# A change to a kernel

A Trainium2 kernel in raw Bass. Each change is traced through the code before it is run; then its result is given, and at the end why.

## The inputs

From the reference program:

~~~python
kernel_name = 'mk_macaron_d2_jaxref_r8_f7df9a'
~~~

The reference program's inputs, by name, type and shape:

~~~text
L0_attn_x: float32 [2, 1024, 256]
L0_attn_ln1_g: float32 [256]
L0_attn_ln1_b: float32 [256]
L0_attn_ln2_g: float32 [256]
L0_attn_ln2_b: float32 [256]
L0_attn_tm_decay: float32 [256]
L0_attn_tm_first: float32 [256]
L0_attn_tm_mk: float32 [1, 1, 256]
L0_attn_tm_mv: float32 [1, 1, 256]
L0_attn_tm_mr: float32 [1, 1, 256]
L0_attn_Wk: float32 [256, 256]
L0_attn_Wv: float32 [256, 256]
L0_attn_Wr: float32 [256, 256]
L0_attn_Wo: float32 [256, 256]
L0_attn_cm_mk: float32 [1, 1, 256]
L0_attn_cm_mr: float32 [1, 1, 256]
L0_attn_Wkey: float32 [1024, 256]
L0_attn_Wval: float32 [256, 1024]
L0_attn_Wcr: float32 [256, 256]
L0_ffn_gate_w: float32 [256, 8]
L0_ffn_w_gate: float32 [8, 256, 176]
L0_ffn_w_up: float32 [8, 256, 176]
L0_ffn_w_down: float32 [8, 176, 256]
L0_ffn_sw_gate: float32 [256, 352]
L0_ffn_sw_up: float32 [256, 352]
L0_ffn_sw_down: float32 [352, 256]
L1_attn_W_in: float32 [768, 256]
L1_attn_b_in: float32 [768]
L1_attn_W_out: float32 [256, 256]
L1_attn_b_out: float32 [256]
L1_ffn_gate_w: float32 [256, 32]
L1_ffn_wg: float32 [32, 256, 96]
L1_ffn_wu: float32 [32, 256, 96]
L1_ffn_wd: float32 [32, 96, 256]
L1_ffn_sg: float32 [256, 192]
L1_ffn_su: float32 [256, 192]
L1_ffn_sd: float32 [192, 256]
~~~

## The kernel

This version passes the check below. Parts that the changes do not touch are left out, as marked.

~~~python
import math
from contextlib import ExitStack
import concourse.bass as bass
from concourse import mybir
F32 = mybir.dt.float32
F32R = mybir.dt.float32r
I32 = mybir.dt.int32
ACT = mybir.ActivationFunctionType
ALU = mybir.AluOpType
AX = mybir.AxisListType
P = 128
D = 256
KD = D // P
BATCH, SEQ = 2, 1024
NTOK = BATCH * SEQ
BT = 512
NB = NTOK // BT
NT = BT // P
TT = NTOK // P
ST = SEQ // P
# ... lines 21 to 25 left out
LAG = 2
# ... lines 27 to 39 left out
LY = [Layer(8, 2, 176, 2), Layer(32, 6, 96, 1)]
# ... lines 41 to 43 left out
SH0, SH1 = 3, 2
# ... lines 45 to 47 left out
HID = 8
SQW = KD * D
VEC = ["ln1_g", "ln1_b", "ln2_g", "ln2_b", "tm_first", "tm_mk", "tm_mv", "tm_mr", "cm_mk", "cm_mr"]
VCOL = {n: KD * i for i, n in enumerate(VEC)}
# ... lines 52 to 61 left out
def chunk_table():
    table, runs, group, prods = [], {}, [0], [0]
    def add(key, kind, f, b, n, banks):
        first = len(table)
        for c in range(n):
            if kind != "c":
                prods[0] += 1
            table.append(Chunk(len(table), kind, f, b, c, n, banks[c % len(banks)], group[0], prods[0]))
        runs[key] = (table[first:], group[0])
# ... lines 71 to 82 stand in the diff
            add(("s", f, b), "s1", f, b, SH1, (2,) if f == 2 else (2, 6))
    return table, runs
# ... lines 85 to 94 stand in the diff
        size = 4
        for n in shape[1:]:
            size *= n
        if at is None:
            at = place[0]
            place[0] += 32 * -(-size // 32)
        return nc.alloc_sbuf_tensor_at(name, shape, dt, offset=at)
    def area(at):
        upto = [at]
        def inside(name, shape, dt):
            n = 4 * math.prod(shape[1:])
# ... lines 106 to 109 left out
    with ExitStack() as ctx:
# ... lines 111 to 126 left out
        mask = sb("mask", [P, NT, 32], F32R)
# ... lines 128 to 147 left out
        XT = sb("XT", [P, TT, D], F32)
        xnt = sb("xnt", [P, TT, D], F32)
        w_at = place[0]
        W0S = sb("W0S", [P, SH0 * 2 * CW0], F32R)
        WSQ = sb("WSQ", [P, 5 * SQW], F32)
        WH = sb("WH", [P, HID * 2 * SQW], F32R)
# ... lines 154 to 178 left out
        XA = inside("XA", [P, 2, NT, D], F32)
# ... lines 180 to 235 left out
        ps = ctx.enter_context(nc.psum_tensor("ps", [P, 8, BT], F32))
        YB, A_BANK, B_BANK = 0, 4, 6
# ... lines 238 to 243 left out
        def up_bank(f, q):
            return A_BANK if twofold(f, q) and q % 2 else TGU
        def down_bank(f, q):
            if f < 2:
                return TY
            return A_BANK + 1 if twofold(f, q) and q % 2 else 3
        S_of = {"s0": S0, "c": S0, "s1": S1}
        HL_of = {"s0": HL0, "c": HL0, "s1": HL1}
        def halves(ch):
            if ch.kind == "s0":
# ... lines 254 to 269 left out
        def tiles_of(b):
            return slice(b * NT, (b + 1) * NT)
        consts_in, consts_ready, raw_in = sem("consts_in"), sem("consts_ready"), sem("raw_in")
        x_landed = [sem(f"x_landed{b}") for b in range(NB)]
        raw_landed = [sem(f"raw_landed{i}") for i in range(SH0)]
# ... lines 275 to 280 left out
        g_used, out_sent, dv = sem("g_used"), sem("out_sent"), sem("dv")
        class NormSems:
            def __init__(self, name):
                self.var, self.inv, self.scale = sem(name + "_var"), sem(name + "_inv"), sem(name + "_scale")
                self.rows, self.turned = sem(name + "_rows"), sem(name + "_turned")
                self.hi, self.lo = sem(name + "_hi"), sem(name + "_lo")
        F_NORM = [NormSems(f"nf{f}") for f in range(4)]
        T1_NORM, T2_NORM, AT_NORM = NormSems("nt1"), NormSems("nt2"), NormSems("nat")
        class RouteSems:
            def __init__(self):
                self.logits = sem("rt_logits")
                self.zed = sem("rt_zed")
                self.score = sem("rt_score")
                self.mask = sem("rt_mask")
                self.ranked = sem("rt_ranked")
                self.slots = sem("rt_slots")
# ... lines 297 to 300 left out
        class ChunkSems:
            def __init__(self):
                self.gu = sem("ck_gu")
                self.silu = sem("ck_silu")
                self.prod = sem("ck_prod")
# ... lines 306 to 308 left out
                self.sum = sem("ck_sum")
        class TileSems:
            def __init__(self):
# ... lines 312 to 314 left out
                self.silu = sem("tl_silu")
# ... lines 316 to 369 left out
        RT, CK, TL, A0, A1 = RouteSems(), ChunkSems(), TileSems(), Mix0Sems(), AttnSems()
# ... lines 371 to 382 left out
        def _(sp):
# ... lines 384 to 386 left out
            for b in range(NB):
                sp.dma_start(XT[:, tiles_of(b), :], x_blocks[b]).then_inc(x_landed[b], 16)
# ... lines 389 to 395 left out
            rows, left = NTOK, LY[0].ROWS
            while left:
                n = min(rows, left)
# ... lines 399 to 430 left out
            sp.wait_ge(CK.gu, RUN["c", 3][0][-1].i + 1)
            sp.wait_ge(CK.gu, RUN["s", 1, 1][0][-1].i + 1)
            sp.wait_ge(F_NORM[1].lo, 2)
            sp.wait_ge(RT.logits, 4 + 2)
            sp.dma_start(W0E[:], w0e).then_inc(w0e_in, 16)
            sp.wait_ge(CK.sum, GROUP["c", 3] + 1)
            def next_weights(i):
                if i == 1:
                    sp.wait_ge(CK.sum, GROUP["s", 1, 3] + 1)
                    sp.wait_ge(RT.logits, 4 + 4)
# ... lines 441 to 448 left out
            def attention_weights(i):
                if i == 3:
                    sp.wait_ge(CK.sum, GROUP["s", 2, 3] + 1)
# ... lines 452 to 454 left out
            sp.wait_ge(CK.sum, GROUP["s", 3, 3] + 1)
            tiles(3)
            for t in range(TT):
                sp.wait_ge(g_used, GATHER0[3] + (t + 1) * LY[1].K)
                sp.dma_start(out[t * P:(t + 1) * P], XT[:, t, :]).then_inc(out_sent, 16)
            sp.wait_ge(out_sent, 16 * TT)
        @block.gpsimd
        def _(pool):
# ... lines 463 to 473 left out
            def inverse(norm, b):
                pool.wait_ge(norm.var, b + 1)
                power(rs[:, 1, tiles_of(b)], rs[:, 0, tiles_of(b)], NT).then_inc(norm.inv, 1)
# ... lines 477 to 480 left out
            def scatter_tile(f, t):
# ... lines 482 to 485 left out
                if t % NT == 0:
                    pool.wait_ge(RT.slots, NB * f + b + 1)
                    pool.wait_ge(F_NORM[f].rows, NT * (b + 1))
                for k in range(ly.K):
                    nc.gpsimd.indirect_dma_start(xd[f // 2][:, :], bass.IndirectOffsetOnAxis(ap=slot_of[:, t, k:k + 1], axis=0),
                                                 xnt[:, t, :], None).then_inc(scattered[f], 16)
            def scatter(f, b):
                for t in range(b * NT, (b + 1) * NT):
                    scatter_tile(f, t)
# ... lines 495 to 504 left out
            inverse(F_NORM[0], 0)
            inverse(F_NORM[0], 1)
            shared_weights(0)
            inverse(F_NORM[0], 2)
            shared_weights(1)
            inverse(F_NORM[0], 3)
            shared_weights(2)
            for b in range(NB):
                scatter(0, b)
            pool.wait_ge(wa_in, 16 * HID)
# ... lines 515 to 523 left out
            for s in range(STAGES):
                b1, b2, n, r = s, s - 1, s - 3, s - 4
                if 0 <= b2 < NB:
                    inverse(T2_NORM, b2)
# ... lines 528 to 532 left out
                if 0 <= n < NB:
                    inverse(F_NORM[1], n)
                if 0 <= b2 < NB:
                    pool.wait_ge(A0.aff2, b2 + 1)
                    if b1 < NB:
                        pool.wait_ge(A0.mv, b1 + 1)
                    else:
                        pool.wait_ge(A0.crm, b2)
                    difference(b2, 1, A0.dl2)
                    pool.wait_ge(T2_NORM.rows, NT * (b2 + 1))
                    pool.wait_ge(A0.xa, b2 + 1)
                    nc.gpsimd.tensor_tensor(XT[:, tiles_of(b2), :], XT[:, tiles_of(b2), :], XA[:, b2 % 2], ALU.add).then_inc(A0.xx, 1)
                if b1 + 1 < NB:
# ... lines 546 to 551 stand in the diff
                    inverse(F_NORM[2], t // NT)
            scatter_tile(2, 0)
            gather(1, 10)
            scatter_tile(2, 1)
            gather(1, 11)
            gather(1, 12)
            scatter_tile(2, 2)
            for t in range(13, TT):
                gather(1, t)
            for t in range(3, TT):
                scatter_tile(2, t)
            for t in range(TT):
                gather(2, t)
                if t in (5, 9, 13):
                    inverse(AT_NORM, (t - 5) // 4)
            for b in range(NB):
                scatter(3, b)
# ... lines 569 to 571 left out
        def _(pe):
            mm = nc.tensor.matmul
            def turn(norm, b, src, bank):
                pe.wait_ge(norm.rows, NT * (b + 1))
                for k in range(KD):
                    for a in range(NT):
                        last = nc.tensor.transpose(ps[:, bank + k, a * P:(a + 1) * P], src[:, b * NT + a, k * P:(k + 1) * P], ident[:, :])
                last.then_inc(norm.turned, 1)
            def logits(f, b, bank):
                ly = LAYER[f]
                pe.wait_ge(F_NORM[f].lo, b + 1)
                for a in range(NT):
                    terms = [(x, g, k) for x, g in ((0, 0), (0, 1), (1, 0)) for k in range(KD)]
                    for i, (x, g, k) in enumerate(terms):
                        last = mm(ps[:, bank, a * ly.E:(a + 1) * ly.E], XH[f, b][:, x, k, a * P:(a + 1) * P], gsplit[f // 2][:, g, k, :],
                                  start=(i == 0), stop=(i == len(terms) - 1))
                last.then_inc(RT.logits, 1)
            def rank(f, b, bank):
                E = LAYER[f].E
                pe.wait_ge(RT.mask, NB * f + b + 1)
                now, nxt = prefix[b % 2], prefix[(b + 1) % 2]
                ranks = ps[:, bank, 0:NT * E].rearrange("p (t e) -> p t e", t=NT)
                mm(ranks, tri[:, :], mask[:, :, 0:E], start=True, stop=False)
                mm(ranks, ones, now[:, :, 0:E], start=False, stop=True)
                half = lambda n: half_page[:, :].broadcast_to([P, n])
                upto = ps[:, bank, NT * E:(2 * NT - 1) * E].rearrange("p (t e) -> p t e", t=NT - 1)
                mm(upto, ones, now[:, 1:NT, 0:E], start=True, stop=False)
                mm(ps[:, bank, NT * E:(2 * NT - 1) * E], ones, half((NT - 1) * E), start=False, stop=True)
                mm(ps[:, bank, (2 * NT - 1) * E:2 * NT * E], ones, nxt[:, 0, 0:E], start=True, stop=False)
                mm(ps[:, bank, (2 * NT - 1) * E:2 * NT * E], ones, half(E), start=False, stop=True).then_inc(RT.ranked, 1)
# ... lines 602 to 604 left out
            def gate_up(ch, ahead):
# ... lines 606 to 610 left out
                else:
                    if ch.first:
                        pe.wait_ge(w_ready, SPLIT0 if ch.kind == "s0" else SPLIT2)
                    pe.wait_ge(F_NORM[ch.f].lo, ch.b + 1)
                    x = XH[ch.f, ch.b]
                for old in ahead:
                    if old.kind == "c":
                        pe.wait_ge(CK.silu, old.i + 1)
                    else:
                        pe.wait_ge(CK.prod, old.prods)
                gate, up, _ = halves(ch)
                for u, w in enumerate((gate, up)):
# ... lines 623 to 625 left out
                    for i, (l, r) in enumerate(terms):
                        last = mm(ps[0:ch.H, ch.bank + u, :], l, r, start=(i == 0), stop=(i == len(terms) - 1))
                last.then_inc(CK.gu, 1)
            def down(ch):
                if ch.first:
                    pe.wait_ge(CK.sum, ch.group)
                    for h in range(2):
                        mm(ps[:, YB + h, :], one[64:P, 0:1].broadcast_to([64, P]), tri[64:P, 0:64].unsqueeze(1).broadcast_to([64, 8, 64]), start=True, stop=False)
                pe.wait_ge(CK.lo, ch.i + 1)
                w = halves(ch)[2]
                for a in range(NT):
                    for i, (ph, pw) in enumerate(((0, 0), (0, 1), (1, 0))):
                        last = mm(ps[:, YB + a // 2, (a % 2) * D:(a % 2 + 1) * D], HL_of[ch.kind][0:ch.H, ph, ch.i % 2, a * P:(a + 1) * P], w[pw],
                                  start=False, stop=(ch.last and i == 2 and a % 2 == 1))
                last.then_inc(CK.down, 1)
# ... lines 641 to 646 left out
            def shared(f, b):
                chunks = RUN["s", f, b][0]
                for i, ch in enumerate(chunks):
# ... lines 650 to 738 left out
            def first_prepare():
                chunks = [ch for b in range(NB) for ch in RUN["s", 0, b][0]]
                def turned(b):
                    if b:
                        pe.wait_ge(F_NORM[0].hi, b)
                    turn(F_NORM[0], b, xnt, B_BANK)
                def first_logits(b):
                    pe.wait_ge(F_NORM[0].hi, b + 1)
                    if b:
                        pe.wait_ge(RT.zed, b)
                    E = LY[0].E
                    x = XP[b]
                    for a in range(NT):
                        for k in range(KD):
                            last = mm(ps[:, A_BANK, a * E:(a + 1) * E], x[:, k, a * P:(a + 1) * P], graw[0][:, k, :], start=(k == 0), stop=(k == KD - 1))
                    last.then_inc(RT.logits, 1)
                def ranked(b):
                    if b:
                        pe.wait_ge(RT.slots, b)
                    rank(0, b, A_BANK + 1)
                def chunk(k):
                    if k == SH0:
                        pe.wait_ge(RT.zed, NB)
                        pe.wait_ge(RT.slots, NB)
# ... lines 763 to 779 left out
                for k in range(2, len(chunks)):
                    chunk(k)
                    if k == 5:
                        expert_row(0, B_BANK)
                for ch in chunks[-2:]:
                    down(ch)
            def route_turn(b):
                if b:
                    pe.wait_ge(RT.score, NB * 2 + b)
                turn(F_NORM[2], b, xnt, TURN2)
            def route_logits(b):
# ... lines 791 to 795 left out
                last.then_inc(RT.logits, 1)
            def route_rank(b):
                if b:
                    pe.wait_ge(RT.slots, NB * 2 + b)
                rank(2, b, ROUTE)
# ... lines 801 to 808 left out
            def prepare2():
# ... lines 810 to 819 left out
                pe.wait_ge(RT.slots, NB * 2 + NB)
                expert_row(2, A_BANK)
            def project(b, i, src, done, ready):
                pe.wait_ge(ready, b + 1)
                for m in range(KD):
                    for k in range(KD):
                        last = mm(ps[:, A_BANK + m, :], square(i, k, m * P, P), src[:, k, :], start=(k == 0), stop=(k == KD - 1))
# ... lines 827 to 834 left out
            def mixing():
                stream = []
                def step(ch):
                    gate_up(ch, taken_over(ch))
                    stream.append(ch)
                def lagging(lag):
                    while len(stream) > lag:
                        down(stream.pop(0))
                for s in range(STAGES):
                    b1, b2, n, r = s, s - 1, s - 3, s - 4
                    chunks = stage_chunks(s)
                    t1, t2, nn, rr = b1 < NB, 0 <= b2 < NB, 0 <= n < NB, 0 <= r < NB
                    for j in range(max(8, len(chunks))):
                        if j < len(chunks):
                            step(chunks[j])
                        if j == 0 and t1:
# ... lines 851 to 853 left out
                                pe.wait_ge(A0.xa, b1)
                            turn(T1_NORM, b1, xnt, A_BANK)
                        if j == 1 and t2:
                            if b2 > 0:
                                pe.wait_ge(A0.sr, b2)
                            turn(T2_NORM, b2, xnt, B_BANK)
                        if j == 3 and t1:
                            pe.wait_ge(A0.aff1, b1 + 1)
                            project(b1, WK, M[0], A0.pk, A0.mk)
# ... lines 863 to 870 stand in the diff
                            pe.wait_ge(A0.kw, b1 + 1)
                            project(b1, WR, M[1], A0.pr, A0.mr)
                        if j == 5 and nn:
                            if rr:
                                pe.wait_ge(RT.slots, NB + r + 1)
                            if t2:
                                pe.wait_ge(A0.aff2, b2 + 1)
                            pe.wait_ge(A0.sr, min(b2, NB))
                            turn(F_NORM[1], n, xnt, B_BANK)
                        if j == 5 and t1:
                            pe.wait_ge(A0.sg, b1 + 1)
                            project(b1, WV, M[0], A0.pv, A0.mv)
                        if j == 6 and nn:
                            logits(1, n, B_BANK)
                        if j == 6 and t1:
                            to_rows(b1, WO, M[1], A0.po, A0.wm, A_BANK)
                        if j == 7 and t2:
                            if nn:
                                pe.wait_ge(RT.zed, NB + n + 1)
                            else:
# ... lines 891 to 897 stand in the diff
                    g = 2 * s + j
                    bank = n % 4
                    if n >= 4:
                        A1.used(pe, s, n - 4)
                    elif s:
                        pe.wait_ge(A1.add, n + 1)
                    else:
                        pe.wait_ge((TL.xT, TL.hid, TL.hT, TL.y)[n], PAIR0[3])
                    if name == "ss":
                        pe.wait_ge(A1.squares, g + 1)
# ... lines 908 to 910 left out
                    elif name == "rn":
# ... lines 912 to 933 left out
            def logits_of(b):
                pe.wait_ge(F_NORM[3].hi, b + 1)
                E = LY[1].E
                if b:
                    pe.wait_ge(RT.score, NB * 3 + b)
                for a in range(NT):
                    for k in range(KD):
                        last = mm(ps[:, A_BANK + 1, a * E:(a + 1) * E], X32[:, k, a * P:(a + 1) * P], graw[1][:, k, :], start=(k == 0), stop=(k == KD - 1))
                last.then_inc(RT.logits, 1)
            def next_turn(b):
                if b:
                    pe.wait_ge(F_NORM[3].lo, b)
                turn(F_NORM[3], b, xnt, B_BANK)
            def next_rank(b):
                if b:
                    pe.wait_ge(RT.slots, NB * 3 + b)
                rank(3, b, A_BANK)
            def first_turns(i):
                if i == 44:
                    turn(AT_NORM, 0, xnt, B_BANK)
                if i == 55:
                    pe.wait_ge(AT_NORM.hi, 1)
                    turn(AT_NORM, 1, xnt, B_BANK)
            def window():
# ... lines 958 to 960 left out
                turn(AT_NORM, 2, xnt, B_BANK)
# ... lines 962 to 973 left out
                turn(AT_NORM, 3, xnt, B_BANK)
# ... lines 975 to 986 left out
                pe.wait_ge(RT.slots, NB * 3 + NB)
                expert_row(3, A_BANK)
# ... lines 989 to 991 left out
            pe.wait_ge(CK.sum, GROUP["s", 0, 3] + 1)
# ... lines 993 to 995 left out
            pe.wait_ge(RT.slots, NB + NB)
            expert_row(1, A_BANK)
            pe.wait_ge(CK.sum, GROUP["s", 1, 3] + 1)
# ... lines 999 to 1001 left out
            pe.wait_ge(CK.sum, GROUP["s", 2, 3] + 1)
            tiles(2, first_turns)
            window()
            pe.wait_ge(CK.sum, GROUP["s", 3, 3] + 1)
            tiles(3)
        @block.scalar
        def _(act):
# ... lines 1009 to 1012 left out
            def rows(norm, b, src):
                act.wait_ge(norm.scale, b + 1)
                for a in range(NT):
                    t = b * NT + a
                    fn(xnt[:, t, :], src[:, a, :], ACT.Identity, bias=rs[:, 2, t:t + 1], scale=rs[:, 1, t:t + 1]).then_inc(norm.rows, 1)
            def high(f, b, bank):
                act.wait_ge(F_NORM[f].turned, b + 1)
                fn(XH[f, b][:, 0], ps[:, bank:bank + 2, :], ACT.Copy).then_inc(F_NORM[f].hi, 1)
            def score(f, b, bank):
                E = LAYER[f].E
                if f < 2:
                    act.wait_ge(RT.zed, NB * f + b + 1)
                    fn(sc[:, tiles_of(b), 0:E], sc[:, tiles_of(b), 0:E], ACT.Exp).then_inc(RT.score, 1)
                else:
                    act.wait_ge(RT.logits, NB * f + b + 1)
                    fn(sc[:, tiles_of(b), 0:E], ps[:, bank, 0:NT * E].rearrange("p (t e) -> p t e", t=NT), ACT.Sigmoid).then_inc(RT.score, 1)
            def silu(ch):
                act.wait_ge(CK.gu, ch.i + 1)
                if ch.i >= 2:
                    act.wait_ge(CK.lo, ch.i - 1)
                fn(S_of[ch.kind][0:ch.H, ch.i % 2, :], ps[0:ch.H, ch.bank, :], ACT.Silu).then_inc(CK.silu, 1)
            def hidden(ch):
                if ch.kind == "c":
                    act.wait_ge(CK.silu, ch.i + 1)
                else:
                    act.wait_ge(CK.prod, ch.prods)
                if ch.i >= 2:
                    act.wait_ge(CK.down, ch.i - 1)
                fn(HL_of[ch.kind][0:ch.H, 0, ch.i % 2, :], S_of[ch.kind][0:ch.H, ch.i % 2, :], ACT.Copy).then_inc(CK.hi, 1)
            def shared(f, b):
                chunks = RUN["s", f, b][0]
                for i, ch in enumerate(chunks):
                    silu(ch)
                    if i:
                        hidden(chunks[i - 1])
                hidden(chunks[-1])
            def first_prepare():
                chunks = [ch for b in range(NB) for ch in RUN["s", 0, b][0]]
                def normed(b):
                    rows(F_NORM[0], b, XT[:, tiles_of(b), :])
                def plain(b):
                    act.wait_ge(F_NORM[0].turned, b + 1)
                    fn(XP[b][:, :, :], ps[:, B_BANK:B_BANK + 2, :], ACT.Copy).then_inc(F_NORM[0].hi, 1)
# ... lines 1056 to 1058 left out
                def chunk(k):
                    silu(chunks[k])
                    if k:
                        hidden(chunks[k - 1])
# ... lines 1063 to 1066 left out
                score(0, 0, A_BANK)
                plain(1)
                normed(3)
                score(0, 1, A_BANK)
                plain(2)
                split_high(0)
                score(0, 2, A_BANK)
                plain(3)
                split_high(1)
                score(0, 3, A_BANK)
# ... lines 1077 to 1082 left out
                hidden(chunks[-1])
            def routed_rows(b):
                rows(F_NORM[2], b, XT[:, tiles_of(b), :])
# ... lines 1086 to 1088 left out
            def route_split(b):
                act.wait_ge(F_NORM[2].hi, b + 1)
                if b >= 2:
                    act.wait_ge(CK.gu, RUN["s", 2, b - 2][0][-1].i + 1)
# ... lines 1093 to 1096 left out
            def route_beside(i):
                if i in (12, 16):
                    routed_rows(i // 4 - 3)
                if i in (13, 17):
                    score(2, i // 4 - 3, TURN2)
            def prepare2():
# ... lines 1103 to 1105 left out
                score(2, 2, TURN2)
# ... lines 1107 to 1115 left out
                score(2, 3, TURN2)
# ... lines 1117 to 1121 left out
            def tiles(f, beside=None, between=None):
# ... lines 1123 to 1137 left out
                def gate(q):
# ... lines 1139 to 1147 left out
                    fn(hid[:, q % 2, 0:m, 0:ly.H], src, ACT.Silu).then_inc(TL.silu, 1)
# ... lines 1149 to 1165 left out
            def lead_rows(b):
# ... lines 1167 to 1169 left out
                for a in range(NT):
                    t = b * NT + a
                    fn(XA[:, b % 2, a, :], XT[:, t, :], ACT.Identity, bias=lead[:, 4, a:a + 1], scale=lead[:, 2, a:a + 1])
                    fn(xnt[:, t, :], XT[:, t, :], ACT.Identity, bias=lead[:, 5, a:a + 1], scale=lead[:, 3, a:a + 1]).then_inc(T1_NORM.rows, 1)
# ... lines 1174 to 1185 left out
            def mixing():
                stream = []
                sent_upto(act, PAIR0[1])
                lead_rows(0)
                for s in range(STAGES):
                    b1, b2, n, r = s, s - 1, s - 3, s - 4
                    chunks = stage_chunks(s)
                    t1, t2, nn, rr = b1 < NB, 0 <= b2 < NB, 0 <= n < NB, 0 <= r < NB
                    for j in range(max(8, len(chunks))):
                        if j < len(chunks):
                            silu(chunks[j])
                        if stream:
                            hidden(stream.pop(0))
                        if j < len(chunks):
                            stream.append(chunks[j])
                        if j == 0 and 0 <= b2 - 1 < NB:
                            act.wait_ge(A0.psr, b2)
                            if b2 - 1 >= 2:
                                act.wait_ge(CK.sum, GROUP["c", b2 - 3] + 1)
                            fn(SR[:, (b2 - 1) % 2].rearrange("p a d -> p (a d)"), ps[:, B_BANK:B_BANK + 2, :].rearrange("p a n -> p (a n)"),
                               ACT.Tanh, scale=0.5).then_inc(A0.sr, 1)
                        if j == 0 and rr:
                            score(1, r, B_BANK)
                        if j == 0 and t2:
                            rows(T2_NORM, b2, XA[:, b2 % 2])
                        if j == 1 and t1:
                            affine(T1_NORM, b1, 0, "ln1_g", "ln1_b", A_BANK, A0.mv, A0.aff1)
                        if j == 2 and t2:
                            affine(T2_NORM, b2, 1, "ln2_g", "ln2_b", B_BANK, A0.crm, A0.aff2)
                        if j == 3 and t1:
# ... lines 1216 to 1218 left out
                            for k in range(KD):
                                last = fn(KW[:, k, :], ps[:, A_BANK + k, :], ACT.Identity, bias=col("tm_first", k))
                            last.then_inc(A0.kw, 1)
                        if j == 3 and nn:
                            rows(F_NORM[1], n, XT[:, tiles_of(n), :])
                        if j == 4 and t1:
                            act.wait_ge(A0.pr, b1 + 1)
                            fn(SG[:, :, :], ps[:, A_BANK:A_BANK + 2, :], ACT.Tanh, scale=0.5).then_inc(A0.sg, 1)
                            act.wait_ge(A0.narg, b1 + 1)
                            fn(KW[:, :, :], Tm[:, :, :], ACT.Exp, scale=-1.0)
                            fn(Tm[:, :, :], Tm[:, :, :], ACT.Exp).then_inc(A0.ex, 1)
                        if j == 5 and t2:
                            act.wait_ge(A0.ckm, b2 + 1)
                            if b2 >= 2:
                                act.wait_ge(CK.gu, RUN["c", b2 - 2][0][-1].i + 1)
                            fn(OPC[b2 % 2][:, 0], M[2][:, :, :], ACT.Copy).then_inc(T2_NORM.hi, 1)
                        if j == 5 and nn:
# ... lines 1236 to 1241 stand in the diff
                act.wait_ge(AT_NORM.turned, b + 1)
                if b >= 2:
                    A1.ready(act, b - 2, "v2")
                fn(XF[:, b % 2], ps[:, bank:bank + 2, :], ACT.Copy).then_inc(AT_NORM.hi, 1)
            def first_turns(i):
                if i == 40:
                    rows(AT_NORM, 0, XT[:, tiles_of(0), :])
                if i == 46:
                    flipped(0, B_BANK)
                if i == 52:
                    rows(AT_NORM, 1, XT[:, tiles_of(1), :])
                if i == 57:
                    flipped(1, B_BANK)
# ... lines 1255 to 1272 left out
            def plain(b):
                act.wait_ge(F_NORM[3].turned, b + 1)
                if b:
                    act.wait_ge(RT.logits, NB * 3 + b)
                fn(X32[:, :, :], ps[:, B_BANK:B_BANK + 2, :], ACT.Copy).then_inc(F_NORM[3].hi, 1)
            def split_high(b):
                fn(XH[3, b][:, 0], ps[:, B_BANK:B_BANK + 2, :], ACT.Copy).then_inc(RT.zed, 1)
            def route_rows(b):
                std(F_NORM[3], b)
                rows(F_NORM[3], b, XT[:, tiles_of(b), :])
            def window():
                rows(AT_NORM, 2, XT[:, tiles_of(2), :])
                keys(0)
                keys(1)
                flipped(2, B_BANK)
                std(AT_NORM, 3)
                std(F_NORM[3], 0)
                rows(F_NORM[3], 0, XT[:, tiles_of(0), :])
# ... lines 1291 to 1293 left out
                score(3, 0, A_BANK + 1)
                rows(F_NORM[3], 1, XT[:, tiles_of(1), :])
                plain(1)
                split_high(1)
                rows(AT_NORM, 3, XT[:, tiles_of(3), :])
                keys(2)
                score(3, 1, A_BANK + 1)
                flipped(3, B_BANK)
                keys(3)
                std(F_NORM[3], 2)
                rows(F_NORM[3], 2, XT[:, tiles_of(2), :])
# ... lines 1305 to 1307 left out
                rows(F_NORM[3], 3, XT[:, tiles_of(3), :])
                score(3, 2, A_BANK + 1)
                plain(3)
                split_high(3)
                score(3, 3, A_BANK + 1)
# ... lines 1313 to 1324 left out
        def _(dve):
# ... lines 1326 to 1344 left out
            def stats(norm, b, src):
                moments(b, src)
                ts(rs[:, 0, tiles_of(b)], mv[:, tiles_of(b), 1], EPS, None, ALU.add).then_inc(norm.var, 1)
            def offsets(norm, b, root=False):
                dve.wait_ge(norm.inv, b + 1)
                if root:
                    st.do(nc.vector.reciprocal(rs[:, 1, tiles_of(b)], rs[:, 3, tiles_of(b)]))
                    st.sync()
                stt(rs[:, 2, tiles_of(b)], mv[:, tiles_of(b), 0], -1.0, rs[:, 1, tiles_of(b)], ALU.mult, ALU.mult).then_inc(norm.scale, 1)
            def lead_stats(b):
                if b:
                    dve.wait_ge(T1_NORM.rows, NT * b)
                moments(b, XT[:, tiles_of(b), :])
# ... lines 1358 to 1370 left out
            def low(f, b, bank):
                dve.wait_ge(F_NORM[f].hi, b + 1)
                tt(XH[f, b][:, 1], ps[:, bank:bank + 2, :], XH[f, b][:, 0].bitcast(F32), ALU.subtract).then_inc(F_NORM[f].lo, 1)
            def zed(f, b, bank):
                E = LAYER[f].E
                logit = ps[:, bank, 0:NT * E].rearrange("p (t e) -> p t e", t=NT)
                dve.wait_ge(RT.logits, NB * f + b + 1)
                st.do(nc.vector.tensor_reduce(smax[:, :], logit, AX.X, ALU.max))
                st.sync()
                tt(sc[:, tiles_of(b), 0:E], logit, smax[:, :].unsqueeze(2).broadcast_to([P, NT, E]), ALU.subtract).then_inc(RT.zed, 1)
            def chosen(f, b):
                ly = LAYER[f]
                E, K, W8 = ly.E, ly.K, ly.E + 8
                t0 = b * NT
                dve.wait_ge(RT.score, NB * f + b + 1)
                nc.vector.memset(idle[:, 0:1], 0.0)
                for a in range(NT):
                    last = nc.vector.max(t8[:, a, :], sc[:, t0 + a, 0:W8])
                st.do(last)
                st.sync()
                if f < 2:
                    st.do(nc.vector.tensor_reduce(tot[:, 0, tiles_of(b)], sc[:, tiles_of(b), 0:E], AX.X, ALU.add))
                else:
                    st.do(nc.vector.tensor_reduce(tot[:, 0, tiles_of(b)], t8[:, :, 0:K], AX.X, ALU.add))
                    st.sync()
                    st.do(ts(tot[:, 0, tiles_of(b)], tot[:, 0, tiles_of(b)], 1e-20, None, ALU.add))
                st.do(nc.vector.memset(t8[:, :, K:8], -1.0))
                st.sync()
                st.do(nc.vector.reciprocal(tot[:, 1, tiles_of(b)], tot[:, 0, tiles_of(b)]))
                nc.vector.memset(idle[:, 0:1], 0.0)
                for a in range(NT):
                    last = nc.vector.match_replace(rest[:, a, 0:W8], t8[:, a, :], sc[:, t0 + a, 0:W8], -2.0)
                st.do(last)
                st.sync()
                if b or f:
                    dve.wait_ge(RT.ranked, NB * f + b)
                now, nxt, couple = prefix[b % 2], prefix[(b + 1) % 2], pick[:, 0:2, :]
                f32 = lambda v: v.bitcast(F32)
                if b == 0:
                    st.do(nc.vector.memset(f32(now[:, 0, 0:E]), 0.0))
                st.do(ts(mask[:, :, 0:E], rest[:, :, 0:E], -2.0, None, ALU.is_equal))
                st.sync()
                st.do(tt(now[:, 1, 0:E], f32(now[:, 0, 0:E]), f32(mask[:, 0, 0:E]), ALU.add))
                st.do(tt(couple[:, :, 0:E], f32(mask[:, 0:NT:2, 0:E]), f32(mask[:, 1:NT:2, 0:E]), ALU.add))
                st.sync()
                st.do(tt(now[:, 2, 0:E], f32(now[:, 0, 0:E]), couple[:, 0, 0:E], ALU.add))
                st.do(tt(couple[:, 1, 0:E], couple[:, 0, 0:E], couple[:, 1, 0:E], ALU.add))
                st.sync()
                tt(now[:, 3, 0:E], f32(now[:, 2, 0:E]), f32(mask[:, 2, 0:E]), ALU.add)
                tt(nxt[:, 0, 0:E], f32(now[:, 0, 0:E]), couple[:, 1, 0:E], ALU.add).then_inc(RT.mask, 1)
            def slots(f, b, bank):
# ... lines 1422 to 1431 left out
                rank, total = ps[:, bank, 0:n], ps[:, bank, n:2 * n]
# ... lines 1433 to 1472 left out
                ts(slot_of[:, tiles_of(b), :], v8[:, tiles_of(b), :], -1.0, BIG, ALU.mult, ALU.add).then_inc(RT.slots, 1)
# ... lines 1474 to 1514 left out
            def prod(ch):
                if ch.kind == "c":
                    return
                dve.wait_ge(CK.silu, ch.i + 1)
                rows = S_of[ch.kind][0:ch.H, ch.i % 2, :]
                tt(rows, rows, ps[0:ch.H, ch.bank + 1, :], ALU.mult).then_inc(CK.prod, 1)
            def low_hidden(ch):
                dve.wait_ge(CK.hi, ch.i + 1)
                hl = HL_of[ch.kind]
                tt(hl[0:ch.H, 1, ch.i % 2, :], S_of[ch.kind][0:ch.H, ch.i % 2, :], hl[0:ch.H, 0, ch.i % 2, :].bitcast(F32), ALU.subtract).then_inc(CK.lo, 1)
            def finish(ch):
                rows = XT[:, tiles_of(ch.b), :].rearrange("p a d -> p (a d)")
                sums = ps[:, YB:YB + 2, :].rearrange("p a n -> p (a n)")
                dve.wait_ge(CK.down, ch.i + 1)
                if ch.kind == "c":
# ... lines 1530 to 1534 left out
                    stt(rows, gate, 0.5, rows, ALU.mult, ALU.add).then_inc(CK.sum, 1)
                else:
                    stt(rows, sums, 0.5, rows, ALU.mult, ALU.add).then_inc(CK.sum, 1)
# ... lines 1538 to 1545 left out
            def gathered(f, m):
                t, k, n = gather_of(f, m)
                if m % LAYER[f].NG == 0:
                    dve.wait_ge(RT.wt, NB * f + t // NT + 1)
                    dve.wait_ge(CK.sum, GROUP["s", f, t // NT] + 1)
# ... lines 1551 to 1553 left out
                stt(XT[:, t, :], G[:, n % G_RING, :], wt[:, t, k:k + 1], XT[:, t, :], ALU.mult, ALU.add).then_inc(g_used, 1)
# ... lines 1555 to 1557 left out
            def tiles(f, per_pair, after, beside=None, ahead=None, between=None):
# ... lines 1559 to 1562 left out
                def gated(q):
                    dve.wait_ge(TL.silu, q + 1)
# ... lines 1565 to 1571 left out
                def rows(q):
                    dve.wait_ge(TL.down, q + 1)
                    if q >= Y_RING:
                        dve.wait_ge(TL.sent[q % Y_RING], 16 * (q // Y_RING))
                    m = ly.tiles_in(q - q0)
                    copy(yo[:, q % Y_RING, 0:m].rearrange("p a d -> p (a d)"), ps[:, down_bank(f, q), 0:m * D]).then_inc(TL.y, 1)
# ... lines 1578 to 1601 left out
            def first_prepare():
                chunks = [ch for b in range(NB) for ch in RUN["s", 0, b][0]]
                def first_stats(b):
                    dve.wait_ge(x_landed[b], 16)
                    stats(F_NORM[0], b, XT[:, tiles_of(b), :])
                def split_low(b):
                    dve.wait_ge(x_split, b + 1)
                    dve.wait_ge(RT.logits, b + 1)
                    tt(XH[0, b][:, 1], XP[b][:, :, :], XH[0, b][:, 0].bitcast(F32), ALU.subtract).then_inc(F_NORM[0].lo, 1)
                def chunk(k):
                    prod(chunks[k])
                    if k:
                        low_hidden(chunks[k - 1])
# ... lines 1615 to 1617 left out
                offsets(F_NORM[0], 0)
                first_stats(1)
                offsets(F_NORM[0], 1)
                first_stats(2)
                zed(0, 0, A_BANK)
                offsets(F_NORM[0], 2)
                chosen(0, 0)
                first_stats(3)
                zed(0, 1, A_BANK)
                slots(0, 0, A_BANK + 1)
                offsets(F_NORM[0], 3)
                chosen(0, 1)
                zed(0, 2, A_BANK)
                slots(0, 1, A_BANK + 1)
                split_low(0)
                chosen(0, 2)
                zed(0, 3, A_BANK)
                slots(0, 2, A_BANK + 1)
                chunk(0)
                chosen(0, 3)
                split_low(1)
                chunk(1)
                slots(0, 3, A_BANK + 1)
                for k in range(2, len(chunks)):
# ... lines 1642 to 1644 left out
                    if k == 6:
                        split_low(3)
                        experts(0, B_BANK)
                low_hidden(chunks[-1])
# ... lines 1649 to 1651 left out
            def route_stats(b):
                dve.wait_ge(g_used, GATHER0[1] + (b + 1) * LY[0].NG)
                stats(F_NORM[2], b, XT[:, tiles_of(b), :])
            def route_slots(b):
                slots(2, b, ROUTE)
# ... lines 1657 to 1659 left out
            def route_ahead(i):
                if i in (12, 16):
                    offsets(F_NORM[2], i // 4 - 3)
            def route_between(i):
                if i in (13, 17):
                    chosen(2, i // 4 - 3)
# ... lines 1666 to 1670 left out
            def prepare2(first):
# ... lines 1672 to 1674 left out
                offsets(F_NORM[2], 2, True)
                gathered_all(1, first + 2, first + 4)
                chosen(2, 2)
# ... lines 1678 to 1688 left out
                offsets(F_NORM[2], 3, True)
                chosen(2, 3)
# ... lines 1691 to 1696 left out
                experts(2, A_BANK)
# ... lines 1698 to 1701 left out
            def mixing():
                stream, summed = [], []
                def finished(lag):
                    while len(summed) > lag:
                        ch = summed.pop(0)
                        if ch.last:
                            finish(ch)
# ... lines 1709 to 1711 left out
                for s in range(STAGES):
                    b1, b2, n, r = s, s - 1, s - 3, s - 4
                    chunks = stage_chunks(s)
                    t1, t2, nn, rr = b1 < NB, 0 <= b2 < NB, 0 <= n < NB, 0 <= r < NB
                    for j in range(max(8, len(chunks))):
                        if j < len(chunks):
                            prod(chunks[j])
                            stream.append(chunks[j])
                            summed.append(chunks[j])
                        if len(stream) > 1 or (stream and j >= len(chunks)):
                            low_hidden(stream.pop(0))
                        if j == 0 and t2:
                            stats(T2_NORM, b2, XA[:, b2 % 2])
                            offsets(T2_NORM, b2)
                        if j == 1 and rr:
                            chosen(1, r)
# ... lines 1728 to 1735 left out
                        if j == 2 and nn:
                            dve.wait_ge(CK.sum, GROUP["c", n] + 1)
                            stats(F_NORM[1], n, XT[:, tiles_of(n), :])
                            offsets(F_NORM[1], n)
# ... lines 1740 to 1744 left out
                        if j == 4 and rr:
                            slots(1, r, B_BANK + 1)
# ... lines 1747 to 1751 left out
                        if j == 5 and t1:
                            dve.wait_ge(A0.pv, b1 + 1)
                            dve.wait_ge(A0.ex, b1 + 1)
                            st.do(tt(KW[:, :, :], KW[:, :, :], ps[:, A_BANK:A_BANK + 2, :], ALU.mult))
# ... lines 1756 to 1760 left out
                        if j == 5 and nn:
                            low(1, n, B_BANK)
# ... lines 1763 to 1767 left out
                        if j == 6 and b1 + 1 < NB:
                            lead_stats(b1 + 1)
                        if j == 6 and nn:
                            zed(1, n, B_BANK)
                        if j == 7 and t1:
                            rows = XA[:, b1 % 2].rearrange("p a d -> p (a d)")
                            dve.wait_ge(A0.po, b1 + 1)
                            stt(rows, ps[:, A_BANK:A_BANK + 2, :].rearrange("p a n -> p (a n)"), 0.5, rows, ALU.mult, ALU.add).then_inc(A0.xa, 1)
                            dve.wait_ge(A0.xa, b1 + 1)
# ... lines 1777 to 1786 stand in the diff
                st.do(tt(XT[:, tiles_of(b), :], XT[:, tiles_of(b), :], xnt[:, tiles_of(b), :], ALU.add))
                st.sync()
                st.do(tt(XT[:, tiles_of(b), :], XT[:, tiles_of(b), :], BROW[:, :].unsqueeze(1).broadcast_to([P, NT, D]), ALU.add))
            def rotated(g, name, dst, done):
                bank = lambda n: (len(SETS) * (g % 2) + SETS.index(n)) % 4
                when = slice((g % 2) * BT, (g % 2 + 1) * BT)
                for part, table, tmp in ((name, COS, TA), (name + "p", SIN, TB)):
                    A1.ready(dve, g, part)
                    stt(tmp[:, :], ps[:, bank(part), :], BCOL[:, WCOL[part]:WCOL[part] + 1], table[:, when], ALU.add, ALU.mult).then_inc(A1.taken, 1)
# ... lines 1796 to 1798 left out
            def key_sums(g):
# ... lines 1800 to 1808 left out
                for k, name in enumerate(("v1", "v2")):
# ... lines 1810 to 1820 left out
            def added(s, h):
                rows = XT[:, s * ST + 2 * h:s * ST + 2 * h + 2, :].rearrange("p t d -> p (t d)")
                dve.wait_ge(A1.y, 4 * s + h + 1)
                tt(rows, rows, ps[:, h, :], ALU.add).then_inc(A1.add, 1)
            def split_low(b):
                dve.wait_ge(RT.zed, NB * 2 + b + 1)
                tt(XH[3, b][:, 1], ps[:, B_BANK:B_BANK + 2, :], XH[3, b][:, 0].bitcast(F32), ALU.subtract).then_inc(F_NORM[3].lo, 1)
            def normed(b):
                stats(AT_NORM, b, XT[:, tiles_of(b), :])
                offsets(AT_NORM, b, b >= 2)
            def first_turns(i):
                NG = LY[1].NG
                if i in (35, 47, 59):
                    b = (i - 35) // 12
                    dve.wait_ge(g_used, GATHER0[2] + (b + 1) * NG)
                    stats(AT_NORM, b, XT[:, tiles_of(b), :])
                if i in (39, 51, 63):
                    offsets(AT_NORM, (i - 39) // 12)
# ... lines 1839 to 1843 left out
            def window(first):
# ... lines 1845 to 1862 left out
                stats(AT_NORM, 3, XT[:, tiles_of(3), :])
                offsets(AT_NORM, 3, True)
# ... lines 1865 to 1867 left out
                stats(F_NORM[f], 0, XT[:, tiles_of(0), :])
                offsets(F_NORM[f], 0, True)
# ... lines 1870 to 1872 left out
                stats(F_NORM[f], 1, XT[:, tiles_of(1), :])
                offsets(F_NORM[f], 1, True)
                rotated(2, "k1", KB[:, 0, 0, :], A1.krot)
                split_low(0)
                chosen(f, 0)
                rotated(2, "q1", QT[:, 0, 0, :], A1.qrot)
                slots(f, 0, A_BANK)
                split_low(1)
                key_sums(2)
                chosen(f, 1)
                residual(2)
                slots(f, 1, A_BANK)
# ... lines 1885 to 1889 left out
                for h in range(ST // 2):
                    added(1, h)
                    if h % 2:
                        b = 2 + h // 2
                        dve.wait_ge(A1.add, 5 + h)
                        stats(F_NORM[f], b, XT[:, tiles_of(b), :])
                offsets(F_NORM[f], 2, True)
                offsets(F_NORM[f], 3, True)
                for b in (2, 3):
                    split_low(b)
                    chosen(f, b)
                    slots(f, b, A_BANK)
                for b in range(NB):
                    shared(f, b)
                experts(f, A_BANK)
# ... lines 1905 to 1942 left out
def expert_table(gate, up, down, ly):
    import numpy as np
    E, H = ly.E, ly.H
# ... lines 1946 to 1999 left out
~~~

## The check

Each version is built for the chip and then run in the instruction-level simulator with its race detector on. The run must end, and the outputs must be finite and agree with the reference within bounds. A version can fail by a data race, a semaphore race, a deadlock, NaN or inf, wrong values, a read of memory that it has not written, or a refusal by the build. The simulator fills memory that was never written with NaN and refuses most reads of bytes that still belong to an earlier tile.

## Change 1, to the kernel above

~~~diff
--- before.py
+++ after.py
@@ -71,12 +71,9 @@
         group[0] += 1
     for b, banks in enumerate(((2, 2, 2), (4, 2, 4), (2, 4, 2), (4, 2, 4))):
         add(("s", 0, b), "s0", 0, b, SH0, banks)
-    add(("c", 0), "c", None, 0, HID, (2, 3))
-    add(("c", 1), "c", None, 1, HID, (2, 3))
-    add(("c", 2), "c", None, 2, HID, (2, 3))
-    add(("s", 1, 0), "s0", 1, 0, SH0, (2,))
-    add(("c", 3), "c", None, 3, HID, (2, 3))
-    for b in range(1, NB):
+    for b in range(NB):
+        add(("c", b), "c", None, b, HID, (2, 3))
+    for b in range(NB):
         add(("s", 1, b), "s0", 1, b, SH0, (2,))
     for f in (2, 3):
         for b in range(NB):
@@ -85,10 +82,9 @@
 CH, RUN = chunk_table()
 GROUP = {key: g for key, (_, g) in RUN.items()}
 def stage_chunks(s):
-    run = lambda *key: RUN[key][0] if key in RUN else []
-    return (run("c", s - 2) if s >= 2 else []) + (run("s", 1, s - 4) if s >= 4 else [])
-STAGES = 8
-STREAM = [ch for s in range(STAGES) for ch in stage_chunks(s)]
+    return RUN["c", s - 2][0] if 2 <= s < 2 + NB else []
+STAGES = 2 + NB
+DRAIN = [ch for b in range(NB) for ch in RUN["s", 1, b][0]]
 def program(nc, x_in, w0s, w0e, wsq, wa0, w1, wsh1, win, wout, gate0, gate1, vecs, rope, bcol, brow, ident_in, tri_in, cvec_in, xd, yd, out):
     place = [32 * -(-nc.sbuf_base // 32)]
     def sb(name, shape, dt, at=None):
@@ -546,6 +542,9 @@
                     inverse_lead(b1 + 1)
                 if 0 <= r < NB:
                     scatter(1, r)
+            inverse(F_NORM[1], NB - 1)
+            for b in range(STAGES - 4, NB):
+                scatter(1, b)
             for t in range(10):
                 gather(1, t)
                 if t in (3, 7):
@@ -863,8 +862,6 @@
                         if j == 3 and rr:
                             if t2:
                                 pe.wait_ge(A0.aff2, b2 + 1)
-                            elif r == NB - 1:
-                                pe.wait_ge(RT.mask, NB + NB)
                             pe.wait_ge(A0.sr, min(b2, NB))
                             rank(1, r, B_BANK + 1)
                         if j == 4 and t1:
@@ -891,7 +888,17 @@
                                 pe.wait_ge(A0.aff2, b2 + 1)
                             to_rows(b2, WCR, M[2], A0.psr, A0.crm, B_BANK)
                         lagging(LAG)
-                    lagging(LAG if s + 1 < STAGES and stage_chunks(s + 1) else 0)
+                for d, ch in enumerate(DRAIN):
+                    step(ch)
+                    if d == 2:
+                        turn(F_NORM[1], NB - 1, xnt, A_BANK)
+                        rank(1, NB - 2, B_BANK + 1)
+                    if d == 3:
+                        logits(1, NB - 1, A_BANK)
+                    if d == 5:
+                        rank(1, NB - 1, A_BANK + 1)
+                    lagging(1)
+                lagging(0)
             def attend(s, n0, n1):
                 for n in range(n0, n1):
                     j, name = n // len(SETS), SETS[n % len(SETS)]
@@ -1236,6 +1243,18 @@
                             high(1, n, B_BANK)
                         if j == 7 and b1 + 1 < NB:
                             lead_rows(b1 + 1)
+                for d, ch in enumerate(DRAIN):
+                    silu(ch)
+                    hidden(stream.pop(0))
+                    stream.append(ch)
+                    if d == 0:
+                        score(1, NB - 2, B_BANK)
+                    if d == 1:
+                        rows(F_NORM[1], NB - 1, XT[:, tiles_of(NB - 1), :])
+                    if d == 2:
+                        high(1, NB - 1, A_BANK)
+                    if d == 4:
+                        score(1, NB - 1, A_BANK)
                 for ch in stream:
                     hidden(ch)
             def flipped(b, bank):
@@ -1777,10 +1796,29 @@
                         if j == 7 and b1 + 1 < NB:
                             lead_offsets(b1 + 1)
                         finished(LAG)
-                    if s + 1 == STAGES or not stage_chunks(s + 1):
-                        for ch in stream:
-                            low_hidden(ch)
-                        finished(0)
+                for d, ch in enumerate(DRAIN):
+                    prod(ch)
+                    stream.append(ch)
+                    summed.append(ch)
+                    low_hidden(stream.pop(0))
+                    finished(1)
+                    if d == 0:
+                        stats(F_NORM[1], NB - 1, XT[:, tiles_of(NB - 1), :])
+                        offsets(F_NORM[1], NB - 1)
+                    if d == 1:
+                        chosen(1, NB - 2)
+                    if d == 2:
+                        low(1, NB - 1, A_BANK)
+                    if d == 3:
+                        slots(1, NB - 2, B_BANK + 1)
+                        zed(1, NB - 1, A_BANK)
+                    if d == 4:
+                        chosen(1, NB - 1)
+                    if d == 6:
+                        slots(1, NB - 1, A_BANK + 1)
+                for ch in stream:
+                    low_hidden(ch)
+                finished(0)
                 experts(1, A_BANK)
             def residual(b):
                 dve.wait_ge(AT_NORM.rows, NT * (b + 1))
~~~

### Trace

1. The diff, hunk by hunk.
- `chunk_table`: runs become c0..c3 (8 chunks each), then the shared runs (1,0)..(1,3) (3 each). Indices `i`, `prods` and `GROUP` are renumbered.
- `stage_chunks`/`STAGES`/`DRAIN`: 6 stages. Stages 2..5 carry c0..c3. `DRAIN` holds the 12 shared chunks.
- Pool: `inverse(F_NORM[1], 3)` and scatters of blocks 2 and 3 move after the loop.
- PE rank at j 3: a `RT.mask` wait is removed.
- PE drain: 12 steps, a turn of block 3 into banks 4 and 5, logits in bank 4, ranks in banks 7 and 5, `lagging(1)`.
- ScalarE drain: `silu`, `hidden`, score, rows and high for block 3.
- VectorE drain: `prod`, `low_hidden`, `finished(1)`, then stats, chosen, low, slots and zed.

2. Table. Does any consumer depend on the old order? Stream order is c0..c3, then s(1,0)..s(1,3), which is the table order, so `CK.gu`, `CK.silu`, `CK.lo` and `CK.down` still count by `ch.i`. `CK.sum` waits use `GROUP` names. The W0E load waits for c3, s(1,1), `F_NORM[1].lo` 2 and `RT.logits` 6, all of which still arrive, only later. Buffer placement is left out, but the W0E waits cover exactly blocks 0 and 1 of `XH`, which does not suggest that block 2 shares bytes with block 0. Nothing is found against the table.

3. Coverage. In the loop n = s-3 gives 0, 1, 2 and r = s-4 gives 0, 1. The drain does n = 3 and r = 2, 3. On Pool, `range(STAGES - 4, NB)` is 2, 3. Each block is normed, ranked and scattered once.

4. Removed rank wait. `elif r == NB - 1: pe.wait_ge(RT.mask, NB + NB)` served r = 3 only, which no longer occurs in the loop. `rank` itself opens with `pe.wait_ge(RT.mask, NB * f + b + 1)`, so nothing is lost.

5. PSUM in the drain. The chunks' gate and up use banks 2 and 3. The turn at d = 2 writes banks 4 and 5, last read in stage 3 by the `A0.po` consumer on VectorE; its wait on `norm.rows` follows `scale`, issued much later by VectorE. `rank(1, 2, B_BANK + 1)` writes bank 7 after mask 7, which comes from `chosen(1, 2)`, after the waits that follow high and low of block 2. `logits(1, 3, A_BANK)` waits for `F_NORM[1].lo` 4, and low had waited for hi, so both readers of bank 4 are done. `rank(1, 3, A_BANK + 1)` waits for mask 8, after low(1, 3). No bank conflict shows.

6. Is there a cycle? At d = 0 PE issues s(1,0)[0], then `lagging(1)` issues down of c3[6] and c3[7]. VectorE d = 0 does `low_hidden(c3[7])`, which feeds those downs. ScalarE has one chunk left in `stream`, so `hidden(c3[7])` runs at d = 0. VectorE d = 0 offsets wait on Pool's inverse, which needs only slots of r = 1, made in stage 5. PE d = 2 needs rows 3 (ScalarE d = 1) and mask 7 (VectorE d = 1). PE d = 3 logits needs low (VectorE d = 2). VectorE d = 3 `finished(1)` waits for down of s(1,0)[2], issued by PE after those logits. PE d = 5 rank needs `chosen` at VectorE d = 4, whose score follows zed at d = 3. Every wait is fed by an earlier step, so no deadlock.

7. VectorE d = 0 in detail. Stage 5 has 8 chunks with `finished(LAG)`, LAG = 2, so `summed` ends as [c3[6], c3[7]]. At d = 0 the append makes three, and `finished(1)` pops both. c3[7] has `ch.last`, so `finish` runs `stt(rows, gate, 0.5, rows, ALU.mult, ALU.add).then_inc(CK.sum, 1)`, writing `XT[:, tiles_of(3), :]`. Then comes directly
`stats(F_NORM[1], NB - 1, XT[:, tiles_of(NB - 1), :])`,
which calls `moments(b, src)` on the same tiles.

8. What orders that read after that write? The loop form has `dve.wait_ge(CK.sum, GROUP["c", n] + 1)` ahead of `stats(F_NORM[1], n, ...)`. The drain copy has no such wait. `finish` goes through `then_inc(CK.sum, 1)`, not `st.do`, so from the printed use of `st` a later `st.sync()` with no `st.do` in between would not cover it. The other VectorE waits in `finish` precede the write.

9. Is queue order enough? The Trainium skill's VectorE page says no: the drain between two VectorE operations does not make a same-engine read-after-write safe, and a following operation was measured reading the tail of a tile stale without a semaphore. The kernel follows that elsewhere, as in `dve.wait_ge(A1.add, 5 + h)` before `stats` and `dve.wait_ge(A0.xa, b1 + 1)` after an `XA` write.

10. Could the body of `moments` hold the wait? Its lines are left out. Its printed signature has neither a semaphore nor a group, and every printed caller that reads rows freshly written by VectorE waits on its own semaphore first (`g_used`, `A1.add`, `CK.sum`). So the printed lines leave `XT` block 3 unordered.

11. Remaining reads of block 3. `rows(F_NORM[1], 3, XT...)` on ScalarE waits on `norm.scale`, which follows stats on VectorE. PE `down` of s(1,0)[0] waits `CK.sum` of c3, which orders PE and not VectorE. The s(1,3) finish comes at the very end, after the rows were consumed. These add no further fault.

12. Weighing. Counts, banks and waits between engines hold, and the drain progresses. The fault met first is the lost `CK.sum` wait at d = 0: VectorE writes `XT` tiles 12..15 and reads them in its next work with nothing between. It is present on every schedule, since both sit back to back in one queue. The forecast is that the race detector reports a data race on `XT`. The remaining doubt is the unseen body of `moments`.

Verdict before the run: it fails with a data race (chance of passing: 7 in 100).

### Result

The version failed with a data race.

~~~text
RaceCondition: Single-core race (core 0)
READ(XT_86) without proper synchronization with prior op WRITE(XT_86) which is DVE instruction #736, but this READ is only synchronized with DVE instructions through #735.
Prior Instruction I-19516 : DVE TensorScalarPtr wait:S[dv]>=305 out=[dt.float32@XT_86_set+3072:[[4096, 128], [1, 1024]]] in=[dt.float32@SR_106_set+1024:[[2048, 128], [1, 1024]], 0.5, dt.float32@XT_86_set+3072:[[4096, 128], [1, 1024]]] op0=AluOpType.mult reverse0=False op1=AluOpType.add reverse1=False apply_transpose=False is_tensor_scalar_addr=False is_scalar_tensor_tensor=True is_tensor_tensor_scan=False negate_second_output=False  update:S[ck_sum]++1
Current Instruction I-19517 : DVE BNStats out=[dt.float32@st6_82_set:[[24, 128], [1, 6]]] in=[dt.float32@XT_86_set+3072:[[4096, 128], [1, 256]]] 
~~~

## Trying a fix

Step 8 found it: I-19516 is the `finish` write of `XT` that bumps `ck_sum`, DVE instruction #736; I-19517 is the first `BNStats` read, synchronized only through #735. The repair can supply `CK.sum` at `GROUP["c", NB - 1] + 1` before `stats`.

~~~diff
--- before.py
+++ after.py
@@ -1804,4 +1804,5 @@
                     finished(1)
                     if d == 0:
+                        dve.wait_ge(CK.sum, GROUP["c", NB - 1] + 1)
                         stats(F_NORM[1], NB - 1, XT[:, tiles_of(NB - 1), :])
                         offsets(F_NORM[1], NB - 1)
~~~

`finished(1)` at d = 0 has already issued the last "c" finish, so the wait can be met and covers its write. Later `CK.sum` increments follow on the same engine, so the count stays safe. The later drain steps pair their banks, ranks and slots without a cycle. The main risk is a fault hidden behind the first, in the left-out `taken_over` or in the placement of `XH`. Chance of passing: 82 in 100.

The patched version passed the check.

The pass confirms that the added `CK.sum` wait closes the race and that the drain's order, banks and counts hold in the simulator; the patched version was not run on a chip. It cures the fault and adds no order beyond what the loop form has. It gives up no part of the change and no overlap that the read could safely have had. The hidden fault that the forecast feared did not appear.

## Why change 1 failed

A read by VectorE of what VectorE has just written needs a semaphore wait or an explicit drain between them; that the drain after each VectorE operation does not make it safe is on the Trainium skill's VectorE page. Before the change, the in-loop `dve.wait_ge(CK.sum, GROUP["c", n] + 1)` at `j == 2` protected block 3 too.

Harm on a chip is unclear: that page measured a stale tail and says that one intervening VectorE operation removes it, while the reported read takes the head of the rows, and the later reads of `moments` are not printed.

The trace in hindsight. Steps 7 and 8 decided it, and both hold. The recounts of masks 7 and 8, `F_NORM[1].lo` 4 and banks 4, 5 and 7 hold as well.

Step 2's "only later" fits the s(1,1) wait alone: the count for c3 falls from 47 to 44, and `F_NORM[1].lo` 2 and `RT.logits` 6 still come in stage 4. Step 6's "needs only slots of r = 1" leaves out `norm.var`, which `inverse` waits for and the `stats` call just before `offsets` supplies. Step 10's "every printed caller" says more than the print shows, since `stats` in `normed` has no printed wait ahead of it. Its "printed signature" is not printed either: only calls of `moments` are.

Step 10 rested on the left-out body of `moments`, step 8 on the unseen `st`, and step 2 partly on a guess about `XH` placement. The message settles the first two: no wait covered the write. The patched version, one line away, settles for the simulator the doubts of steps 2, 5 and 6 on order, banks and cycles. Step 11 named no second fault, and none showed.

To carry over. When a pipelined loop's last trip is moved into a hand-written epilogue, compare each copied call with its loop form and keep the wait in front of it unless another wait already gives the same order or the copy no longer touches what it guarded (as a turn moved to other banks), also where writer and reader are both VectorE instructions issued back to back.
